# Placement of the block-2 attention-output loads relative to the FFN prelude, in the shared 22-slot SBUF tag

A Trainium2 kernel in Tile, reviewed for correctness before it was run.

## The reference

~~~python
import numpy as np
import jax
import jax.numpy as jnp
def _softmax(x, axis=-1):
    return jax.nn.softmax(x, axis=axis)
def _gelu(x):
    return jax.nn.gelu(x, approximate=True)
def _silu(x):
    return jax.nn.silu(x)
def _sigmoid(x):
    return jax.nn.sigmoid(x)
def _layernorm(x, axis=-1, eps=1e-05):
    m = jnp.mean(x, axis=axis, keepdims=True)
    v = jnp.var(x, axis=axis, keepdims=True)
    return (x - m) / jnp.sqrt(v + eps)
def _scatter_add(tgt, idx, src, axis=0):
    return tgt.at[idx].add(src)
def _segment_sum(src, seg, n):
    return jax.ops.segment_sum(src, seg, n)
kernel_name = 'mk_sandwich_d1_jaxref_r8_e9f66d'
def setup_inputs(seed: int=0):
    np.random.seed(seed)
    _w = jnp.asarray
    def _L0_attn_setup():
        import jax, jax.numpy as jnp
        import numpy as np
        BLOCK = 32
        NUM_HEADS = 16
        HEAD_DIM = 128
        FP4_GRID = jnp.array([0.0, 0.5, 1.0, 1.5, 2.0, 3.0, 4.0, 6.0], dtype=jnp.float32)
        def quantize_to_mxfp4(w, block_size=BLOCK):
            D, F = w.shape
            blocks = w.reshape(D // block_size, block_size, F)
            amax = jnp.max(jnp.abs(blocks), axis=1)
            e = jnp.floor(jnp.log2(jnp.maximum(amax, 1e-12) / 6.0))
            scale = jnp.exp2(e)
            v = blocks / scale[:, None, :]
            idx = jnp.argmin(jnp.abs(jnp.abs(v)[..., None] - FP4_GRID), axis=-1)
            codes = jnp.sign(v) * FP4_GRID[idx]
            return (codes.reshape(D, F).astype(jnp.float32), scale.astype(jnp.float32))
        def _mxfp4_matmul(x, codes, scales, block_size=BLOCK):
            w = codes * jnp.repeat(scales, block_size, axis=0)
            return x @ w
        key = jax.random.key(seed)
        ks = jax.random.split(key, 9)
        B, S, D = (2, 256, 256)
        feat = NUM_HEADS * HEAD_DIM
        x = jax.random.normal(ks[0], (B, S, D), dtype=jnp.float32)
        def make_w(k, din, dout):
            w = jax.random.normal(k, (din, dout), dtype=jnp.float32) * (1.0 / np.sqrt(din))
            return quantize_to_mxfp4(w, BLOCK)
        wq_codes, wq_scales = make_w(ks[1], D, feat)
        wk_codes, wk_scales = make_w(ks[2], D, feat)
        wv_codes, wv_scales = make_w(ks[3], D, feat)
        wo_codes, wo_scales = make_w(ks[4], feat, D)
        bq = jnp.zeros((feat,), jnp.float32)
        bk = jnp.zeros((feat,), jnp.float32)
        bv = jnp.zeros((feat,), jnp.float32)
        bo = jnp.zeros((D,), jnp.float32)
        return {'x': x, 'wq_codes': wq_codes, 'wq_scales': wq_scales, 'bq': bq, 'wk_codes': wk_codes, 'wk_scales': wk_scales, 'bk': bk, 'wv_codes': wv_codes, 'wv_scales': wv_scales, 'bv': bv, 'wo_codes': wo_codes, 'wo_scales': wo_scales, 'bo': bo}
    _L0_attn_in = _L0_attn_setup()
    def _L0_ffn_setup():
        import jax, jax.numpy as jnp
        import numpy as np
        H = 256
        I = 176
        E = 8
        K = 2
        B, S = (2, 256)
        key = jax.random.key(seed)
        k0, k1, k2, k3, k4 = jax.random.split(key, 5)
        scale = 1.0 / np.sqrt(H)
        x = jax.random.normal(k0, (B, S, H), dtype=jnp.float32)
        Wr = jax.random.normal(k1, (H, E), dtype=jnp.float32) * scale
        Wg = jax.random.normal(k2, (E, H, I), dtype=jnp.float32) * scale
        Wu = jax.random.normal(k3, (E, H, I), dtype=jnp.float32) * scale
        Wd = jax.random.normal(k4, (E, I, H), dtype=jnp.float32) * (1.0 / np.sqrt(I))
        return {'x': x, 'Wr': Wr, 'Wg': Wg, 'Wu': Wu, 'Wd': Wd}
    _L0_ffn_in = _L0_ffn_setup()
    _d = {'L0_attn_x': _L0_attn_in['x'], 'L0_attn_wq_codes': _L0_attn_in['wq_codes'], 'L0_attn_wq_scales': _L0_attn_in['wq_scales'], 'L0_attn_bq': _L0_attn_in['bq'], 'L0_attn_wk_codes': _L0_attn_in['wk_codes'], 'L0_attn_wk_scales': _L0_attn_in['wk_scales'], 'L0_attn_bk': _L0_attn_in['bk'], 'L0_attn_wv_codes': _L0_attn_in['wv_codes'], 'L0_attn_wv_scales': _L0_attn_in['wv_scales'], 'L0_attn_bv': _L0_attn_in['bv'], 'L0_attn_wo_codes': _L0_attn_in['wo_codes'], 'L0_attn_wo_scales': _L0_attn_in['wo_scales'], 'L0_attn_bo': _L0_attn_in['bo'], 'L0_ffn_Wr': _L0_ffn_in['Wr'], 'L0_ffn_Wg': _L0_ffn_in['Wg'], 'L0_ffn_Wu': _L0_ffn_in['Wu'], 'L0_ffn_Wd': _L0_ffn_in['Wd']}
    _x0 = _d['L0_attn_x']
    _d['L0_attn_x'] = jax.random.normal(jax.random.fold_in(jax.random.key(seed), 1), (1, 2048, 256), dtype=_x0.dtype)
    del _x0
    return _d
def reference(L0_attn_x, L0_attn_wq_codes, L0_attn_wq_scales, L0_attn_bq, L0_attn_wk_codes, L0_attn_wk_scales, L0_attn_bk, L0_attn_wv_codes, L0_attn_wv_scales, L0_attn_bv, L0_attn_wo_codes, L0_attn_wo_scales, L0_attn_bo, L0_ffn_Wr, L0_ffn_Wg, L0_ffn_Wu, L0_ffn_Wd):
    def _L0_attn_ref(x, wq_codes, wq_scales, bq, wk_codes, wk_scales, bk, wv_codes, wv_scales, bv, wo_codes, wo_scales, bo):
        import jax, jax.numpy as jnp
        import numpy as np
        BLOCK = 32
        NUM_HEADS = 16
        HEAD_DIM = 128
        FP4_GRID = jnp.array([0.0, 0.5, 1.0, 1.5, 2.0, 3.0, 4.0, 6.0], dtype=jnp.float32)
        def quantize_to_mxfp4(w, block_size=BLOCK):
            D, F = w.shape
            blocks = w.reshape(D // block_size, block_size, F)
            amax = jnp.max(jnp.abs(blocks), axis=1)
            e = jnp.floor(jnp.log2(jnp.maximum(amax, 1e-12) / 6.0))
            scale = jnp.exp2(e)
            v = blocks / scale[:, None, :]
            idx = jnp.argmin(jnp.abs(jnp.abs(v)[..., None] - FP4_GRID), axis=-1)
            codes = jnp.sign(v) * FP4_GRID[idx]
            return (codes.reshape(D, F).astype(jnp.float32), scale.astype(jnp.float32))
        def _mxfp4_matmul(x, codes, scales, block_size=BLOCK):
            w = codes * jnp.repeat(scales, block_size, axis=0)
            return x @ w
        B, S, D = x.shape
        q = _mxfp4_matmul(x, wq_codes, wq_scales) + bq
        k = _mxfp4_matmul(x, wk_codes, wk_scales) + bk
        v = _mxfp4_matmul(x, wv_codes, wv_scales) + bv
        q = q.reshape(B, S, NUM_HEADS, HEAD_DIM)
        k = k.reshape(B, S, NUM_HEADS, HEAD_DIM)
        v = v.reshape(B, S, NUM_HEADS, HEAD_DIM)
        scores = jnp.einsum('bqhd,bkhd->bhqk', q, k) / jnp.sqrt(jnp.float32(HEAD_DIM))
        attn = jax.nn.softmax(scores, axis=-1)
        out = jnp.einsum('bhqk,bkhd->bqhd', attn, v).reshape(B, S, NUM_HEADS * HEAD_DIM)
        return _mxfp4_matmul(out, wo_codes, wo_scales) + bo
    def _L0_ffn_ref(x, Wr, Wg, Wu, Wd):
        import jax, jax.numpy as jnp
        import numpy as np
        H = 256
        I = 176
        E = 8
        K = 2
        B, S = (2, 256)
        router_logits = jnp.einsum('bsh,he->bse', x, Wr)
        probs = jax.nn.softmax(router_logits.astype(jnp.float32), axis=-1)
        topk_w, topk_idx = jax.lax.top_k(probs, K)
        topk_w = topk_w / jnp.sum(topk_w, axis=-1, keepdims=True)
        onehot = jax.nn.one_hot(topk_idx, E, dtype=topk_w.dtype)
        combine = jnp.einsum('bsk,bske->bse', topk_w, onehot)
        g = jnp.einsum('bsh,ehi->besi', x, Wg)
        u = jnp.einsum('bsh,ehi->besi', x, Wu)
        h = jax.nn.silu(g) * u
        y = jnp.einsum('besi,eih->besh', h, Wd)
        out = jnp.einsum('bse,besh->bsh', combine.astype(x.dtype), y)
        return out
    x = L0_attn_x
    x = x + _layernorm(_L0_attn_ref(_layernorm(x, axis=-1), L0_attn_wq_codes, L0_attn_wq_scales, L0_attn_bq, L0_attn_wk_codes, L0_attn_wk_scales, L0_attn_bk, L0_attn_wv_codes, L0_attn_wv_scales, L0_attn_bv, L0_attn_wo_codes, L0_attn_wo_scales, L0_attn_bo), axis=-1)
    x = x + _layernorm(_L0_ffn_ref(_layernorm(x, axis=-1), L0_ffn_Wr, L0_ffn_Wg, L0_ffn_Wu, L0_ffn_Wd), axis=-1)
    return x
_drawn_inputs = setup_inputs
def setup_inputs(seed=0):
    import zlib
    import numpy as np
    out = dict(_drawn_inputs(seed))
    spreads = {'L0_attn_bq': (0.0, 0.1),
     'L0_attn_bk': (0.0, 0.1),
     'L0_attn_bv': (0.0, 0.1),
     'L0_attn_bo': (0.0, 0.1)}
    factors = {}
    for name, (base, spread) in spreads.items():
        noise = np.random.default_rng([zlib.crc32(name.encode()), seed]).standard_normal(out[name].shape)
        drawn = base * np.exp(spread * noise) if base else spread * noise
        out[name] = jnp.asarray(drawn.astype(out[name].dtype))
    for name, factor in factors.items():
        out[name] = (out[name] * factor).astype(out[name].dtype)
    return out
~~~

## The kernel before

This version deadlocked:

~~~text
DeadlockException: Deadlock detected!
Tile oi_17791 (needed by I-17792, InstDMACopy from kernel.py::620) is waiting for a slot of tag 'x' of pool 'kqv' (bufs=22); all of that tag's slots are held by at_17399, draw_17781, draw_17783, gu_raw_17723, gu_raw_17725, gu_raw_17727, o_last_17377, o_last_17698, oi_17729, oi_17731, oi_17733, oi_17735, oi_17785, oi_17787, oi_17789, v_13678, v_14219, v_14753, v_15283, wo_1154, wo_871, x1_0_16511.
If the tiles on a line above must be live at the same time, raise bufs= for their tag or give some of them another tag.
  line 1110, in kernel: with tile.TileContext(nc) as tc:
~~~

Parts that the change does not touch are left out, as marked.

~~~python
from contextlib import ExitStack
import concourse.bass as bass
import concourse.tile as tile
from concourse import bass_isa, mybir
from concourse.masks import make_identity
from concourse._compat import with_exitstack
F32 = mybir.dt.float32
F32R = mybir.dt.float32r
BF = mybir.dt.bfloat16
HP = mybir.dt.float16
I32 = mybir.dt.int32
U32 = mybir.dt.uint32
AF = mybir.ActivationFunctionType
ALU = mybir.AluOpType
AX = mybir.AxisListType
PSUM = bass.MemoryType.PSUM
DRAM = bass.MemoryType.DRAM
S = 2048
D = 256
NH = 16
F = NH * 128
NT = S // 128
E = 8
I = 176
EI = E * I
NCH = EI // 128
EPS = 1e-5
ISQ = 1.0 / 128.0 ** 0.5
XS = 1024.0
PS = 16384.0
NX = 22
# ... lines 32 to 54 left out
):
    nc = tc.nc
    const = ctx.enter_context(tc.tile_pool(name="const", bufs=1))
    dram = ctx.enter_context(tc.tile_pool(name="dram", bufs=1, space=DRAM))
    ot_d = [dram.tile([128, 2, NH - 1, 2, 256], HP, name=f"ot_d{b}") for b in range(4)]
    nhalf = const.tile([128, 4], F32)
    nc.gpsimd.memset(nhalf, -0.5)
    bT = const.tile([128, 3, NH], F32)
    bqs = const.tile([128, 2, NH], F32)
    sig = const.tile([128, 4, 3], F32)
    ssc = const.tile([128, 2], F32)
    sgv = const.tile([128, 1], F32)
    def rstd_of(mv, n, pool):
        v = pool.tile([128, n], F32, name="ln_v")
        nc.vector.tensor_scalar(v, mv[:, :, 1], EPS, None, ALU.add)
        r = pool.tile([128, n], F32, name="ln_r")
# ... lines 71 to 73 left out
    ident = const.tile([128, 128], F32)
    iota8 = const.tile([128, 8], F32)
    one3 = const.tile([3, 128], F32)
    bvT = bT[:, 2]
    bv3 = const.tile([128, NH, 3], BF)
    rst = const.tile([128, 2, E], F32)
    rw = const.tile([128, 2, 2, E], F32R)
    res = const.tile([128, 2, NH], F32)
# ... lines 82 to 94 left out
    small = ctx.enter_context(tc.tile_pool(name="small", bufs=4))
    proj_ctx = ExitStack()
    xpool = proj_ctx.enter_context(tc.tile_pool(name="xT", bufs=1, side="right"))
    xnT = xpool.tile([128, NT, 4, 128], HP)
    wpool = proj_ctx.enter_context(tc.tile_pool(name="w", bufs=2, side="right"))
    stage = proj_ctx.enter_context(tc.tile_pool(name="stage", bufs=1, side="right"))
    W = {}
    raw = {}
    def load_w(p, which, piece):
# ... lines 104 to 109 left out
        if piece == 0:
            raw[(p, which)] = (
                stage.tile([128, 2, 256], F32, name="st_s"),
                stage.tile([128, 2, 256], F32, name="st_c"),
# ... lines 114 to 153 left out
    IX = {"q": 0, "k": 1, "v": 2}
# ... lines 155 to 159 left out
    def dequant(p, which):
# ... lines 161 to 164 left out
        w = wpool.tile([128, 2, 256], BF, name="w" + which)
        nc.gpsimd.tensor_tensor(w, cd, sc, ALU.mult)
        W[(p, which)] = w
    psA = ctx.enter_context(tc.tile_pool(name="psA", bufs=1, space=PSUM))
    psS = ctx.enter_context(tc.tile_pool(name="psS", bufs=3, space=PSUM))
    def s_pair():
        return psS.tile([128, 2, 512], F32, name="s", tag="s", bufs=3)
    kqv = ctx.enter_context(tc.tile_pool(name="kqv", bufs=2))
    soft_ctx, pt_ctx = ExitStack(), ExitStack()
    K = {}
    Q = {}
    V = {}
# ... lines 177 to 180 left out
    def proj_psum(tag):
        if tag == "s":
            return s_pair()[:, 0]
        return psA.tile([128, 512], F32, name="pj", tag=tag)
    KP = {}
    def kq_tile(which, h, b):
        if which == "q":
            return kqv.tile([128, 2, 512], HP, name="qT", bufs=3)
        if b % 2 == 0:
            KP[h] = kqv.tile([128, 2, 2, 512], HP, name="kT", tag="x", bufs=NX)
        return KP[h][:, b % 2]
    def proj_qk(which, h, b, tag="pj", wide=None):
# ... lines 193 to 210 left out
        else:
            t32 = wide.tile([128, 512], F32, name="t32")
# ... lines 213 to 216 left out
    def proj_v(p, t0, n, tag="pj", wide=None):
# ... lines 218 to 228 left out
        if t0 % 4 == 0:
            V[(p, t0 // 4)] = kqv.tile([128, 2, 4, 256], HP, name="v", tag="x", bufs=NX)
# ... lines 231 to 238 left out
        else:
            t32 = wide.tile([128, 512], F32, name="t32")[:, : n * 256].rearrange(
# ... lines 241 to 249 left out
    with tc.tile_pool(name="start", bufs=4) as st:
        xv = x.rearrange("b (c p t) d -> p (b c) t d", p=128, t=4)
        xts = [st.tile([128, 4, D], F32, name="xt") for c in range(4)]
        s8 = st.tile([8, 2, 128], F32, bufs=1)
        smax = st.tile([128, 3, 128], F32, bufs=1)
        b48 = st.tile([48, 128], F32, bufs=1)
        sc8 = st.tile([8, 3, 256], F32, bufs=1)
# ... lines 257 to 270 left out
        ):
            nc.gpsimd.dma_start(out=sc8[:, i], in_=scales[:, 0:256])
            cd = st.tile([128, 2, 256], F32, name="cd0", bufs=3)
# ... lines 274 to 277 left out
        for q in range(4):
            hs = slice(4 * q, 4 * q + 4)
            wc = kqv.tile([128, 4, D], F32, name="woc", tag="x", bufs=NX)
            nc.sync.dma_start(out=wc, in_=co[:, hs])
            ws = kqv.tile([128, 4, D], F32, name="wos", tag="x", bufs=NX)
# ... lines 283 to 290 left out
        def scale_bcast(which, ps):
# ... lines 292 to 296 left out
            sc = st.tile([128, 2, 256], F32, name="sc0", bufs=3)
            raw[(0, which)] = (ps.rearrange("p (k n) -> p k n", k=2), sc, cd)
        sm = st.tile([128, 8], F32, bufs=1)
        t3 = st.tile([3, 6], F32, bufs=1)
        sgp = {}
        def sig_bias():
            ps = psA.tile([128, 512], F32, name="bps", tag="pj")
# ... lines 304 to 314 left out
        def sig_rows():
            ps = psA.tile([128, 512], F32, name="smt", tag="pj")
            nc.tensor.transpose(ps[:3, :128], sm[:, 0:3], ident)
            sgp["t"] = ps
        def sig_pow():
# ... lines 320 to 326 left out
            ps = psA.tile([128, 512], F32, name="sgb", tag="pj")
# ... lines 328 to 343 left out
        def ln0_stats(c, between=None):
            mvs[c] = st.tile([128, 4, 2], F32, name="mv")
            bs = st.tile([128, 4, 6], F32, name="bs")
# ... lines 347 to 352 left out
            v = st.tile([128, 4], F32, name="v0")
# ... lines 354 to 356 left out
            rs[c] = st.tile([128, 4], F32, name="r0")
            nc.gpsimd.tensor_tensor(rs[c], v, nhalf, ALU.pow)
        def ln0_nb(c):
            nbs[c] = st.tile([128, 4], F32, name="nb0")
# ... lines 361 to 363 left out
        def ln0_norm(c, eng):
            xns[c] = st.tile([128, 4, D], F32, name="xn", bufs=4)
# ... lines 366 to 412 left out
        scale_bcast("v", psA.tile([128, 512], F32, name="scv", tag="pv"))
# ... lines 414 to 444 left out
    pt = pt_ctx.enter_context(tc.tile_pool(name="pt", bufs=3, reuse_waits="tile"))
    soft = soft_ctx.enter_context(tc.tile_pool(name="soft", bufs=2, reuse_waits="tile"))
    PT, PTL = {}, {}
# ... lines 448 to 464 left out
    def softmax(pair, m):
        p = soft.tile([128, S], F32, name="p")
# ... lines 467 to 477 left out
    def high_part(h, t, m, p):
        ph = kqv.tile([128, S], HP, name="ph", tag="x", bufs=NX)
        nc.scalar.activation(ph, p, AF.Copy, scale=m[:, 6:7])
        if t % 2 == 0:
            PT[(h, t // 2)] = pt.tile([128, 2, 16, 128], HP, name="pth")
# ... lines 483 to 486 left out
    LOW = {}
    def low_half(half, h, t, m, p, ph):
        if half == 0:
            LOW[(h, t)] = kqv.tile([128, S], HP, name="pl", tag="x", bufs=NX)
# ... lines 491 to 495 left out
        if half == 1:
            if t % 2 == 0:
                PTL[(h, t // 2)] = pt.tile([128, 2, 16, 128], HP, name="ptl")
# ... lines 499 to 505 left out
    PV_ORDER = [(c, i) for c in range(16) for i in (0, 1)]
    PV_ORDER += [(c, 2) for c in range(16)]
    def pv_part(h, b, e):
        if e == 0:
            pvps[(h, b)] = psA.tile([128, 512], F32, name="pv")
# ... lines 511 to 520 left out
        if e == 7:
            if h == NH - 1:
                o = kqv.tile([128, 2, 2, 256], HP, name="o_last", tag="x", bufs=NX)
                O15[b] = o
            else:
                o = soft.tile([128, 2, 2, 256], HP, name="o", bufs=1)
# ... lines 527 to 532 left out
            else:
                t32 = soft.tile([128, 512], F32, name="t32")
# ... lines 535 to 544 left out
    QK = {0: ("q", 0, 1), 2: ("k", 1, 0), 4: ("q", 0, 2), 6: ("k", 1, 1),
          8: ("q", 0, 3), 10: ("k", 1, 2), 12: ("q", 1, 0), 14: ("k", 1, 3)}
    LASTQ = {0: 1, 1: 2, 4: 3}
# ... lines 548 to 574 left out
    def dequant_wo(j):
        sc, cd = wo_raw[j // 2]
        if j % 4 == 0:
            wo.append(kqv.tile([128, 8, D], BF, name="wo", tag="x", bufs=NX))
# ... lines 579 to 581 left out
    def bias_row():
        pb = psA.tile([128, 512], F32, name="pb", tag="pj")
# ... lines 584 to 588 left out
        b3 = small.tile([3, D], F32, name="b3", bufs=1)
        nc.scalar.copy(b3, pb[:3, :D])
        return b3
    def bias_row2(b3):
        pb2 = psA.tile([128, 512], F32, name="pb2", tag="pj")
# ... lines 594 to 600 left out
    def load_gu(src, i, pool, tag, bufs, eng=None):
        kc, eh = divmod(i, 2)
        stg = pool.tile([128, 4, I], F32, name="gu_raw", tag=tag, bufs=bufs)
# ... lines 604 to 615 left out
    OIN = {}
    def load_oi(b, half, j, tag="x", eng=None):
        n = 4 if j < 3 else 3
        oi = kqv.tile([128, n, 2, 256], HP, name="oi", tag=tag, bufs=NX)
# ... lines 620 to 624 left out
    PVLAG = 9
    NS = NH * NT
# ... lines 627 to 629 left out
    AT, MV, XT, CT = {}, {}, {}, {}
    OPS = {}
    def aux_psum(shape, dtype, name, tag):
        if tag == "s":
            return psS.tile(shape, dtype, name=name + "_s", tag="s", bufs=3)
        return psA.tile(shape, dtype, name=name, tag=tag)
    def op_mm(b, half, js, tag="pj", part=3):
        if js[0] == 0:
            if half == 0:
                AT[b] = kqv.tile([128, 4, D], F32, name="at", tag="x", bufs=NX)
                MV[b] = small.tile([128, 4, 2], F32, name="mv")
# ... lines 641 to 672 left out
    def stats(src, mv, t0, t1):
        bs = small.tile([128, 4, 6], F32, name="bs")
# ... lines 675 to 690 left out
    def ln_b2(b):
        MV2[b] = small.tile([128, 4, 2], F32, name="mv2")
# ... lines 693 to 697 left out
    XV = x.rearrange("b (c p t) d -> p (b c) t d", p=128, t=4)
    GW_LOAD = {1: 0, 3: 1, 5: 2, 7: 3}
    GW_SPLIT = {5: 0, 7: 1, 9: 2, 11: 3}
    OI_LOAD = {
# ... lines 702 to 704 left out
    OI_USE = {
# ... lines 706 to 709 left out
    def early(t):
        nonlocal crow, brow
        if t == 7:
            crow = small.tile([128, D], F32, name="crow", bufs=1)
            brow = kqv.tile([128, D], F32, name="brow", tag="x", bufs=NX)
# ... lines 715 to 721 left out
        if t in (8, 10, 12):
            load_oi(0, 0, t // 2 - 4, eng=nc.scalar)
    def late(t):
        nonlocal gw
        if t == 5:
            proj_ctx.close()
            rp = ctx.enter_context(tc.tile_pool(name="gw", bufs=1, side="right"))
            gw = rp.tile([128, 2, 2, NCH, 128], F32R)
# ... lines 730 to 739 left out
        if t in OI_LOAD:
            load_oi(*OI_LOAD[t], eng=nc.scalar)
        if t == 0:
            X1[0] = kqv.tile([128, 4, D], F32, name="x1_0", tag="x", bufs=NX)
# ... lines 744 to 749 left out
    for g in range(NS + 2):
        h, t = divmod(g, NT)
        live = g < NS
        if live:
            m = small.tile([128, 8], F32, name="m", bufs=6)
# ... lines 755 to 800 left out
        if g == NS:
            ust = [load_gu(wu, i, kqv, "x", NX) for i in range(4)]
            for j in range(4):
                load_oi(1, 1, j)
    UEND = 2 * (NS + 2)
    def tr(b, kc, tag="pj"):
        xn = AT[b]
        if kc == 0 and b == 0:
            XT[b] = [
                kqv.tile([128, 2, 512], F32R, name="xT0", tag="x", bufs=NX)
                for _ in range(2)
            ]
        elif kc == 0:
            xt = tl.tile([128, 2, 2, 512], F32R, name="xT", bufs=2)
            XT[b] = [xt[:, 0], xt[:, 1]]
        xh, xl = XT[b]
        ps = aux_psum([128, 512], F32, "trp", tag)
        for t in range(4):
            nc.tensor.transpose(ps[:, bass.ts(t, 128)], xn[:, t, bass.ts(kc, 128)], ident)
        nc.scalar.copy(xh[:, kc], ps)
        nc.vector.tensor_tensor(xl[:, kc], ps, xh[:, kc].bitcast(F32), ALU.subtract)
    LGT, LG, CW = {}, {}, {}
    def router_a(b, tag="pj"):
        xT = XT[b]
        ps = aux_psum([8, 512], F32, "rp", tag)
        n = 0
        for kc in range(2):
            for a, w in ((0, 0), (1, 0), (0, 1)):
                nc.tensor.matmul(
                    ps, rw[:, w, kc, :], xT[a][:, kc, :], start=(n == 0), stop=(n == 5)
                )
                n += 1
        if b == 0:
            LGT[b] = kqv.tile([8, 512], F32, name="lgT0", tag="x", bufs=NX)
        else:
            LGT[b] = tl.tile([8, 512], F32, name="lgT", tag="sg", bufs=3)
        nc.scalar.copy(LGT[b], ps)
    def router_b(b, tag="pj"):
        ps = aux_psum([128, 4, 8], F32, "lgp", tag)
        for t in range(4):
            nc.tensor.transpose(ps[:, t], LGT[b][:, bass.ts(t, 128)], ident[:8, :8])
        lg = small.tile([128, 4, 8], F32, name="lg", bufs=1)
        nc.vector.tensor_copy(lg, ps)
        mx = small.tile([128, 4, 8], F32, name="mx", bufs=1)
        ix = small.tile([128, 4, 8], U32, name="ix", bufs=1)
        for t in range(4):
            nc.vector.max(mx[:, t, :], lg[:, t, :])
        for t in range(4):
            nc.vector.max_index(ix[:, t, :], mx[:, t, :], lg[:, t, :])
        d12 = small.tile([128, 4, 2], F32, name="d12", bufs=1)
        nc.vector.tensor_tensor(d12[:, :, 0], mx[:, :, 0], mx[:, :, 1], ALU.subtract)
        nc.vector.tensor_tensor(d12[:, :, 1], mx[:, :, 1], mx[:, :, 0], ALU.subtract)
        w12 = small.tile([128, 4, 2], F32, name="w12", bufs=1)
        nc.scalar.activation(w12, d12, AF.Sigmoid)
        ixf = small.tile([128, 4, 2], F32, name="ixf", bufs=1)
        nc.vector.tensor_copy(ixf, ix[:, :, 0:2])
        LG[b] = (ixf, w12)
    def router_c(b):
        ixf, w12 = LG.pop(b)
        cw = small.tile([128, 2, 4, 8], F32, name="cw", bufs=1)
        sh = [128, 2, 4, 8]
        io = iota8.unsqueeze(1).unsqueeze(1).to_broadcast(sh)
        nc.vector.tensor_tensor(
            cw, io, ixf.rearrange("p t j -> p j t").unsqueeze(3).to_broadcast(sh),
            ALU.is_equal,
        )
        nc.vector.tensor_tensor(
            cw, cw, w12.rearrange("p t j -> p j t").unsqueeze(3).to_broadcast(sh), ALU.mult
        )
        cx = tl.tile([128, 4, 8, 16], F32, name="cx", tag="sg", bufs=3)
        sx = [128, 4, 8, 16]
        nc.vector.tensor_tensor(
            cx, cw[:, 0].unsqueeze(3).to_broadcast(sx), cw[:, 1].unsqueeze(3).to_broadcast(sx),
            ALU.add,
        )
        CW[b] = cx
    CU = {}
    def router_d(b, tag="pj"):
        cx = CW.pop(b)
        pc = aux_psum([128, 512], F32, "pct", tag)
        for t in range(4):
            nc.tensor.transpose(
                pc[:, bass.ts(t, 128)], cx[:, t].rearrange("p e r -> p (e r)"), ident
            )
        CU[b] = tl.tile([128, 512], F32, name="cu", bufs=2)
        nc.scalar.copy(CU[b], pc)
    HS, DPS = {}, {}
    def gate_up(b, c):
        xT = XT[b]
        ps = psS.tile([128, 2, 512], F32, name="gup", tag="s", bufs=3)
        for i, w in enumerate((gw, uw)):
            n = 0
            for kc in range(2):
                for a, wl in ((0, 0), (1, 0), (0, 1)):
                    nc.tensor.matmul(
                        ps[:, i], w[:, wl, kc, c], xT[a][:, kc, :],
                        start=(n == 0), stop=(n == 5),
                    )
                    n += 1
        sg = tl.tile([128, 512], F32, name="sg", bufs=3)
        cu = CU[b]
        cg = tl.tile([128, 512], F32, name="cg", bufs=2)
        hh = tl.tile([128, 2, 512], F32R, name="hh", bufs=3)
        ends = b == 3 and c >= NCH - 2
        parts = 2 if b == 3 and c == NCH - 1 else 1
        def low(f):
            fs = bass.ts(f, 512 // parts)
            nc.scalar.copy(hh[:, 0, fs], sg[:, fs])
            (nc.vector if ends else nc.gpsimd).tensor_tensor(
                hh[:, 1, fs], sg[:, fs], hh[:, 0, fs].bitcast(F32), ALU.subtract
            )
        for f in range(parts):
            fs = bass.ts(f, 512 // parts)
            nc.scalar.activation(sg[:, fs], ps[:, 0, fs], AF.Sigmoid)
            nc.vector.tensor_tensor(sg[:, fs], sg[:, fs], ps[:, 0, fs], ALU.mult)
            nc.vector.tensor_tensor(cg[:, fs], cu[:, fs], ps[:, 1, fs], ALU.mult)
            if f > 0:
                low(f - 1)
            nc.vector.tensor_tensor(sg[:, fs], sg[:, fs], cg[:, fs], ALU.mult)
        low(parts - 1)
        HS[(b, c)] = hh
    def down(b, c):
        hh = HS.pop((b, c))
        if c == 0:
            two = psS.tile([128, 4, D], F32, name="dps", tag="s", bufs=3)
            one = psA.tile([128, 2, D], F32, name="dpa", tag="pj") if b == 3 else two
            DPS[b] = (one, two)
        for t in range(4):
            dps = DPS[b][t // 2]
            tc_ = bass.ts(t, 128)
            for i, (a, w) in enumerate(((0, 0), (0, 1), (1, 0))):
                nc.tensor.matmul(
                    dps[:, t, :], hh[:, a, tc_], dw[:, w, c],
                    start=(c == 0 and t % 2 == 0 and i == 0),
                    stop=(c == NCH - 1 and t % 2 == 1 and i == 2),
                )
    YT = {}
    def fin0(b):
        y = kqv.tile([128, 4, D], F32, name="y", tag="x", bufs=NX)
        nc.scalar.copy(y, DPS.pop(b)[1])
        YT[b] = y
    MV3, R3 = {}, {}
    def fin1(b):
        MV3[b] = small.tile([128, 4, 2], F32, name="mv3")
        stats(YT[b], MV3[b], 0, 4)
        R3[b] = rstd_of(MV3[b], 4, small)
    def fin2(b):
        y = YT[b]
        norm(y, y, MV3[b], R3[b])
        nc.vector.tensor_tensor(y, y, X1[b], ALU.add)
        nc.sync.dma_start(
            out=OV[:, b], in_=y
        )
    def loads(b, n=8):
        for i in range(n):
            load_oi(b, i // 4, i % 4)
    def fin_last(b):
        y = kqv.tile([128, 4, D], F32, name="y", tag="x", bufs=NX)
        mv = small.tile([128, 4, 2], F32, name="mv3")
        r = []
        for half, dps in enumerate(DPS[b]):
            t0 = 2 * half
            stats(dps, mv, t0, t0 + 2)
            r.append(rstd_of(mv[:, t0 : t0 + 2], 2, small))
        nb = small.tile([128, 2], F32, name="nb", bufs=1)
        for t in range(2):
            nc.vector.tensor_scalar(
                y[:, t, :], DPS[b][0][:, t, :], mv[:, t, 0:1], r[0][:, t : t + 1],
                ALU.subtract, ALU.mult,
            )
        nc.vector.scalar_tensor_tensor(
            nb, mv[:, 2:4, 0], -1.0, r[1], ALU.mult, ALU.mult
        )
        for t in range(2):
            nc.scalar.activation(
                y[:, 2 + t, :], DPS[b][1][:, 2 + t, :], AF.Identity,
                bias=nb[:, t : t + 1], scale=r[1][:, t : t + 1],
            )
        for half in range(2):
            ts_ = slice(2 * half, 2 * half + 2)
            nc.vector.tensor_tensor(y[:, ts_], y[:, ts_], X1[b][:, ts_], ALU.add)
            nc.sync.dma_start(out=OV[:, b, ts_], in_=y[:, ts_])
    OV = out.rearrange("b (c p t) d -> p (b c) t d", p=128, t=4)
    dsrc = wd.rearrange("e i d -> (e i) d").rearrange("(p c) d -> p c d", c=NCH)
    def load_d(c0):
        stg = kqv.tile([128, 4, D], F32, name="draw", tag="x", bufs=NX)
        c1 = min(c0 + 4, NCH)
        nc.sync.dma_start(out=stg[:, : c1 - c0], in_=dsrc[:, c0:c1])
        return stg, c0, c1
    def split_d(stg, c0, c1):
        split_piece((dw[:, 0, c0:c1], dw[:, 1, c0:c1]), stg[:, : c1 - c0], True)
    def load_x1(b):
        if b == 1:
            X1[b] = kqv.tile([128, 4, D], F32, name="x1_1", tag="x", bufs=NX)
        else:
            X1[b] = kqv.tile([128, 4, D], F32, name=f"x1_{b}", tag="x", bufs=NX)
        nc.sync.dma_start(out=X1[b], in_=XV[:, b])
    pv_unit(UEND)
    soft_ctx.close()
    nc.scalar.activation(sgv, ssc[:, 0:1], AF.Sigmoid)
    uwp = ctx.enter_context(tc.tile_pool(name="uw", bufs=1, side="right", reuse_waits="tile"))
    uw = uwp.tile([128, 2, 2, NCH, 128], F32R)
    d0 = load_d(0)
    d1 = load_d(4)
    loads(2)
    split_gu(uw, 0, ust[0], True)
    tr(0, 0, "s")
    pv_unit(UEND + 1)
    split_gu(uw, 1, ust[1], False)
    tr(0, 1, "s")
    pv_unit(UEND + 2)
    split_gu(uw, 2, ust[2], True)
    router_a(0, "s")
    pv_unit(UEND + 3)
    split_gu(uw, 3, ust[3], False)
    router_b(0, "s")
    pv_unit(UEND + 4)
    pt_ctx.close()
    tl = ctx.enter_context(tc.tile_pool(name="tl", bufs=1, reuse_waits="tile"))
    dw = tl.tile([128, 2, NCH, D], F32R)
    router_c(0)
    split_d(*d0)
    load_x1(1)
    op_mm(1, 1, (0, 1), "s")
    router_d(0, "s")
    split_d(*d1)
    op_mm(1, 1, (2, 3), "s")
    ln_a(1)
    d2 = load_d(8)
    PREP = {
        0: [ln_c],
        1: [lambda b: tr(b, 0)],
        2: [lambda b: tr(b, 1)],
        3: [router_a],
        4: [router_b],
        5: [router_c],
        6: [router_d],
    }
    PREP2 = {
        5: [lambda b: op_pass(b, 0)],
        7: [lambda b: op_pass(b, 1)],
        8: [ln_a],
        9: [ln_b1],
        10: [ln_b2],
    }
    FIRST = {
        0: [lambda: ln_b1(1)],
        1: [lambda: ln_b2(1)],
        2: [lambda: ln_c(1), lambda: split_d(*d2), lambda: load_x1(2)],
        3: [lambda: op_pass(2, 0, "pv")],
        5: [lambda: tr(1, 0), lambda: op_pass(2, 1, "pv"), lambda: loads(3, 7)],
        6: [lambda: tr(1, 1)],
        7: [lambda: router_a(1)],
        8: [lambda: router_b(1), lambda: router_c(1), lambda: ln_a(2)],
        9: [lambda: router_d(1), lambda: ln_b1(2)],
        10: [lambda: ln_b2(2)],
    }
    FIN = {2: fin1, 3: fin2}
    for q in range(4 * NCH + 2):
        b, c = divmod(q, NCH)
        if b < 4:
            gate_up(b, c)
        if q >= 2:
            pb, pc_ = divmod(q - 2, NCH)
            down(pb, pc_)
            if pc_ == NCH - 1 and pb < 3:
                fin0(pb)
        if b == 0:
            for f in FIRST.get(c, []):
                f()
        elif b < 3:
            for f in PREP.get(c, []):
                f(b + 1)
        if b == 1:
            for f in PREP2.get(c, []):
                f(b + 2)
        if 0 < b < 4 and c in FIN:
            FIN[c](b - 1)
        if (b, c) == (1, 3):
            load_oi(3, 1, 3)
            load_x1(3)
    fin_last(3)
_INS = [
    "L0_attn_x", "L0_attn_wq_codes", "L0_attn_wq_scales", "L0_attn_bq",
    "L0_attn_wk_codes", "L0_attn_wk_scales", "L0_attn_bk",
    "L0_attn_wv_codes", "L0_attn_wv_scales", "L0_attn_bv",
    "L0_attn_wo_codes", "L0_attn_wo_scales", "L0_attn_bo",
    "L0_ffn_Wr", "L0_ffn_Wg", "L0_ffn_Wu", "L0_ffn_Wd",
]
def kernel(**inputs):
    import numpy as np
    import concourse.bacc as bacc
    from concourse.bass_utils import run_bass_kernel_spmd
    nc = bacc.Bacc("TRN2", target_bir_lowering=False, num_devices=1)
    arrays, args = {}, []
    def add(name, a):
        a = np.ascontiguousarray(a)
        arrays[name] = a
        args.append(
            nc.dram_tensor(name, a.shape, mybir.dt.from_np(a.dtype), kind="ExternalInput").ap()
        )
    for name in _INS:
        add(f"in_{name}", inputs[name])
    sel8 = np.zeros((8, 2, 128), np.float32)
    for kc in range(2):
        for p in range(128):
            sel8[4 * kc + p // 32, kc, p] = 1.0
    add("const_sel8", sel8)
    args.append(nc.dram_tensor("out_0", (1, S, D), F32, kind="ExternalOutput").ap())
    with tile.TileContext(nc) as tc:
        sandwich(tc, *args)
    r = run_bass_kernel_spmd(nc, [arrays], core_ids=[0])
    return r.results[0]["out_0"]
~~~

## The change

The change relieves pressure on tag `x` of pool `kqv` at the hand-over from attention to the FFN. The eight `oi` loads for block 2 no longer precede the first transposes. Four are issued after `load_x1(1)`, once the last `pv_unit` has been emitted, and the other four follow `load_d(8)`. The transposed activations and router logits of block 0 therefore get slots first, while the loads still lead their use in `op_pass(2, ...)` by several loop steps.

~~~diff
--- before.py
+++ after.py
@@ -1001,9 +1001,8 @@
     uwp = ctx.enter_context(tc.tile_pool(name="uw", bufs=1, side="right", reuse_waits="tile"))
     uw = uwp.tile([128, 2, 2, NCH, 128], F32R)
     d0 = load_d(0)
     d1 = load_d(4)
-    loads(2)
     split_gu(uw, 0, ust[0], True)
     tr(0, 0, "s")
     pv_unit(UEND + 1)
     split_gu(uw, 1, ust[1], False)
@@ -1020,14 +1019,17 @@
     dw = tl.tile([128, 2, NCH, D], F32R)
     router_c(0)
     split_d(*d0)
     load_x1(1)
+    loads(2, 4)
     op_mm(1, 1, (0, 1), "s")
     router_d(0, "s")
     split_d(*d1)
     op_mm(1, 1, (2, 3), "s")
     ln_a(1)
     d2 = load_d(8)
+    for j in range(4):
+        load_oi(2, 1, j)
     PREP = {
         0: [ln_c],
         1: [lambda b: tr(b, 0)],
         2: [lambda b: tr(b, 1)],
~~~

## The check

The check is the build for the chip, then a run in the instruction-level simulator with its race detector on. The run must end, and the outputs must be finite and agree with the reference within bounds. The ways it can end:

A. it passes
B. a data race: two accesses to the same memory (SBUF, PSUM or DRAM) that nothing orders, a PSUM bank conflict among them
C. a semaphore race: a wait that different increments can meet, or an increment or clear that is not ordered with a wait and can change what the wait sees
D. deadlock or hang: instructions wait on each other for ever, whether the build finds the cycle, the simulator stops, or the run times out
E. NaN or inf turns up in an output or on the way
F. wrong values: finite, but they differ from the reference by more than the check allows
G. a read of memory that was never written or still holds another tile's data, or an access out of bounds
H. the build refuses the kernel: no space, an operand or instruction that the hardware rules do not allow, or a check of the builder such as low-precision accumulation
I. the chip stops the program with an error

## The review, before the run

**Slots of tag `x` (22), the greatest risk.** The old report lists 22 holders: wo 2, v 4, x1_0 1, at 1, o_last 2, gu_raw 3, oi(1,1) 4, draw 2 and oi(2,0) 3. The fourth `oi` stood ahead of both `xT0` tiles in first-write order. `router_a(0)` could not run without `xT0`. The `v` tiles and the remaining `gu_raw` tiles were still held behind that stall.

New order after `d1`:
- Before any release there are 2 + 4 + 1 + 2 (AT[0], AT[1]) + 2 + 4 (gu_raw) + 4 (oi) + 2 (draw) = 21.
- The first `xT0` takes slot 22. The second needs one release. `split_gu(uw, 0, ust[0], True)` gives back one `gu_raw` and needs no new slot of this tag. The old report shows that it can finish, because only three of the four `gu_raw` tiles were still held.
- The transposes of `tr(0, 1)` also release AT[0]. They write PSUM tag `s`, which has three buffers.
- After `split_gu` 1 to 3 the count is 18. `lgT0` makes 19 and the last `o_last` in `pv_unit(UEND + 4)` makes 20. The four `v` tiles and `lgT0` then go, leaving 15.
- `load_x1(1)` makes 16 and `loads(2, 4)` makes 20, even with both draws still held. `d2` makes 21. The last `oi(2,1)` loads may wait for releases by `split_d` and `op_mm(1, 1, ...)`. Both read tiles that already have slots, and neither reads the new loads.
- Settled after the prelude: wo 2, x1 2, AT[1], o_last 2, xT0 2, oi 8, d2 = 18.
- In the loop, `x1_2` makes 19 and AT[2] at most 20. `op_pass(2, 0)` returns four, and `op_pass(2, 1)` returns four plus O15[2]. That leaves about 10, and `loads(3, 7)` makes 17.
- Trips (1,1) and (1,3) add `y`, the last `oi` and `x1_3`, after `xT0` and AT[1] are gone. There is no cycle.

**Indices of the moved loads.** `loads(2, 4)` covers `(2, 0, 0..3)` and the new loop covers `(2, 1, 0..3)`, so all eight appear once. `op_pass(2, 0)` at c=3 and `op_pass(2, 1)` at c=5 both follow them. `ot_d` holds heads 0 to 14, whose stores precede the loads in the program, and the DRAM tile dependency orders them.

**Queue order.** The newly delayed DMAs have no `oi(1,1)`, `d0`, `d1` or `x1_1` load behind them. A DMA waiting for a slot therefore does not hide the input of the work that would release that slot.

**Rings in `tl`.** `hh` has three buffers for the two-trip lag between `gate_up` and `down`, which is enough. `xT` and `cu` have two each, and the older owner finishes before the third allocation. `lgT` and `cx` each occupy one of three `sg` slots briefly.

**PSUM.** Tag `s` takes six banks; `pj` and `pv` take one each. In `down`, `start` fires once per bank at even t, and odd t uses the other columns of that bank. The Trainium skill's page "PSUM — Partial Sum Buffer" says such a first matmul clears the whole bank's written bits, so the odd columns overwrite first and then accumulate. `dps` holds one `s` slot while `gate_up` rotates through the other two.

**Pool reuse.** `uw` and `tl` take space from closed pools, and the change leaves these lifetimes alone. Visible tiles of the final phase come to roughly 207,000 bytes per partition before `const` and `small`, so space is tight but unaltered.

**Numerics and reads.** Arithmetic, dtypes and shapes are unchanged. Each `oi` tile is written by its load before `op_mm` reads it.

**Least trusted.** The prelude from `d1` through `tr(0, 0, "s")` peaks at 22 of 22. The bodies of `op_mm` and `op_pass`, partly left out, come second, because the earlier build never scheduled past this point.

Chances: A 0.69, B 0.05, C 0.01, D 0.11, E 0.01, F 0.05, G 0.02, H 0.05, I 0.01.

Forecast: A.

## The result

The version passed the check.

## Why

The change moves only DMA loads of `oi` tiles, and the version before it deadlocked over slots. The order of first writes in tag `x` therefore decides the outcome.

**What the old report shows.** The tiles `gu_raw_17723`, `gu_raw_17725` and `gu_raw_17727` are followed directly by `oi_17729` at the same spacing. They are therefore the last three of the four tiles in `ust`, and `ust[0]` had already been given back. `oi_17729` to `oi_17735` are the four loads of `load_oi(1, 1, j)`. `oi_17785` to `oi_17789` are the first three of the old `loads(2)`, and the waiter `oi_17791` is the fourth, load `(2, 0, 3)`.

In code order the 22 holders come first, then the waiter. The rest of `loads(2)` and both `xT0` tiles of `tr(0, 0, "s")` come after it. Tiles of one tag are first written in code order, so `xT0` could not get a slot, and neither `tr(0, 0, "s")` nor `router_a(0, "s")` could finish.

The `v`, `draw` and remaining `gu_raw` holders are read by later prelude work. Visible lines for this are `split_gu(uw, 1, ust[1], False)` and `split_d(*d0)`. The left-out bodies hide exactly what kept each reader from running.

**Why the new order has room.**
- Taking the three block-2 `oi` tiles out of the report leaves 19 holders. The two `xT0` tiles make 21 of 22, and `lgT0` would fill the last slot even with no further release.
- The last `o_last` may then need a release. The splits of `ust[1]` to `ust[3]` stand before it and show no new tile of this tag.
- After `pv_unit(UEND + 4)` the four `v` tiles can go, and `lgT0` goes after `router_b(0, "s")`.
- With the `gu_raw` tiles also gone, about 15 remain: 19, plus two `xT0`, `lgT0` and one `o_last`, less three `gu_raw`, four `v` and `lgT0`. `load_x1(1)` and `loads(2, 4)` add five, which makes about 20 with both `draw` tiles still held.
- `load_d(8)` and the loop over `load_oi(2, 1, j)` add five more, so some must wait for releases. Both `draw` tiles and the four `oi` tiles of (1, 1) are freed by `split_d(*d0)`, `split_d(*d1)` and the two `op_mm(1, 1, ...)` calls. These precede that loop and read tiles already loaded. With these releases done and the five new tiles placed, about 18 or 19 slots are held.

**Values.** `loads(2, 4)` yields (2, 0, 0) to (2, 0, 3), and the loop yields (2, 1, 0) to (2, 1, 3). All eight still load once, before `op_pass(2, 0, "pv")` at c = 3 and `op_pass(2, 1, "pv")` at c = 5 of `FIRST`. Arithmetic is untouched, and the passing run confirms the outputs and found no race.

**A slip that would break it.** Keeping all eight block-2 loads ahead of `tr(0, 0, "s")` is the slip that the earlier version shows. Four loads there already overran the tag, since 19 plus 4 is 23. Leaving out the second loop would leave `op_pass(2, 1, "pv")` without its inputs (not run).

**Not settled.** The report names one `at` tile, while the prelude uses both `AT[0]` and `AT[1]`. It is most likely `AT[1]`: its number follows that of the first listed `o_last`, and `op_mm(1, 1, ...)` still needs that tile. The visible reads of `AT[0]` are the transposes of `tr(0, 0, "s")` and `tr(0, 1, "s")`, which write PSUM and need no `xT0` slot, so `AT[0]` may have been returned before the stall. The left-out parts keep this from being certain. How many slots are free at the new peak, and whether eight loads at the new place would also pass, is not shown (not run).

## On a chip

The build settles the slots, but accuracy and timing on a chip remain open: the Trainium skill, in "ScalarE: Activation LUTs", says that functions such as the `Sigmoid` used in `gate_up` come from fitted tables with an error budget. Nothing shown says whether the simulator reproduces those tables or the chip's DMA timing.

## The review in hindsight

The forecast of A was right. The deciding step was to read the old report as a list in code order: the fourth `oi` "stood ahead of both `xT0` tiles in first-write order". It then followed releases through the new prelude and checked that the moved loads wait only on work that does not need them. Checking that the eight index pairs appear once, before both `op_pass` calls, closed the wrong-value risk that the moved indices could bring.

Two counts need to be read together. The review lists "at 1" among the old holders, then counts "2 (AT[0], AT[1])" to reach 21 before any release. The report is a later state: without the three block-2 `oi` tiles it has 19 holders, with `ust[0]` returned and one `at` tile listed. Adding back that `gu_raw` tile and one `at` tile gives the same 21, so the counts agree if one `at` had been returned by then. The claim that the prelude "peaks at 22 of 22" in `tr(0, 0, "s")` is thus a worst case before releases, not a state that was seen. The review did not say outright why only one `at` is listed, though its remark that the transposes of `tr(0, 1)` release `AT[0]` would explain it.

## What to carry to other kernels

When a deadlock report names a waiting tile, match its holders to code lines by their numbers, then list what comes after the waiter in the same tag. A prefetch placed ahead of a tile that the releasing work needs can stop the kernel. When prefetches are moved, start the new count from the report's own holders, add back tiles that had been released by then but may still be held in the new order, and check both that each wait can be met by earlier work and that every load still occurs once before its use.
